# A change to a kernel

A Trainium2 kernel in raw Bass. Each change is traced through the code before it is run; then its result is given, and at the end why.

## The inputs

From the reference program:

~~~python
kernel_name = 'mk_metaformer_d1_conv_nchw512_r2_175e06'
~~~

The reference program's inputs, by name, type and shape:

~~~text
x: float32 [2, 256, 32, 32]
L0_conv_q_w1: float32 [128, 256]
L0_conv_q_g1: float32 [128]
L0_conv_q_b1: float32 [128]
L0_conv_q_w2: float32 [128, 128]
L0_conv_q_g2: float32 [128]
L0_conv_q_b2: float32 [128]
L0_conv_k_w1: float32 [128, 512]
L0_conv_k_g1: float32 [128]
L0_conv_k_b1: float32 [128]
L0_conv_k_w2: float32 [128, 128]
L0_conv_k_g2: float32 [128]
L0_conv_k_b2: float32 [128]
L0_conv_v_w: float32 [128, 512]
L0_conv_v_g: float32 [128]
L0_conv_v_b: float32 [128]
L0_conv_o_w: float32 [256, 128]
L0_conv_o_g: float32 [256]
L0_conv_o_b: float32 [256]
L0_ffn_Wg: float32 [256, 8]
L0_ffn_W1: float32 [8, 256, 1024]
L0_ffn_b1: float32 [8, 1024]
L0_ffn_W2: float32 [8, 1024, 256]
L0_ffn_b2: float32 [8, 256]
~~~

## The kernel

This version passes the check below. Parts that the changes do not touch are left out, as marked.

~~~python
from contextlib import ExitStack
import concourse.bass as bass
from concourse import mybir
F32 = mybir.dt.float32
F32R = mybir.dt.float32r
I32 = mybir.dt.int32
U32 = mybir.dt.uint32
ALU = mybir.AluOpType
ACT = mybir.ActivationFunctionType
AX = mybir.AxisListType
P = 128
B, C, N = 2, 256, 1024
TC = 128
KC = C // P
TOK = B * N
NBLK = TOK // P
UNIT = 512
UNITS = TOK // UNIT
BLKU = UNIT // P
E, H = 8, 1024
HJ = H // P
MBLK = TOK // P
LEAST = 2
BLOCKS = 2 * TOK // P + LEAST * E
TMAX = BLOCKS // 2
WIDE = 3
TILE = WIDE * P
TILES = TMAX + 3
SLOTS = TILES * WIDE
HALF = NBLK // 2
ROW = C + E
RING = 4
WCOLS = KC * H + HJ * C
PIECE = WCOLS // HJ
SCALE = float(TC) ** -0.5
CHAN_EPS, TOK_EPS, GATE_EPS = 1e-6, 1e-5, 1e-6
def metaformer_kernel(nc, x_tok_d, q1_d, q2_d, k1_d, k2_d, v_d, o_d, aff_d, og_d, ob_d,
                      wg_d, w1_d, b1_d, w2_d, b2_d, out_d):
    ctx = ExitStack()
    with ctx:
        def sb(name, shape, dt=F32, stack=ctx):
            return stack.enter_context(nc.sbuf_tensor(name, shape, dt))
        def sem(name):
            return ctx.enter_context(nc.semaphore(name))
        xs_d = nc.dram_tensor("xn_rows", (TOK, ROW), F32, kind="Internal").ap()
# ... lines 46 to 69 left out
        x1 = sb("x1", [P, NBLK, C])
# ... lines 71 to 110 left out
        b2b = sb("b2b", [P, E * C], stack=s_t)
        sb("pad", [P, 4 * TOK + 2 * NBLK * TC + 2 * N - (RING + 2 * HJ + 2 * KC) * TILE - E * C], stack=s_t)
        score_next = sb("score_next", [P, WIDE, E])
        score = sb("score", [P, WIDE, E])
# ... lines 115 to 123 left out
        y_sum = sb("y_sum", [P, WIDE, C], stack=s_y2)
        y_out = sb("y_out", [P, WIDE, C], stack=s_y2)
# ... lines 126 to 164 left out
        before = sb("before", [P, 2, E + 1])
# ... lines 166 to 172 left out
        flags = sb("flags", [1, E])
        bounds = sb("bounds", [1, 2, E], I32)
        pos3 = sb("pos3", [P, 2, HALF, E])
        posf = sb("posf", [P, 2, HALF])
# ... lines 177 to 183 left out
        slot_t = sb("slot_t", [P, P])
        empty = sb("empty", [P, TILES, WIDE])
        row_in = sb("row_in", [P, TILES, WIDE], U32)
        row_out = sb("row_out", [P, TILES, WIDE], U32)
        idx_in = sb("idx_in", [P, WIDE], U32)
        idx_out = sb("idx_out", [P, WIDE], U32)
        banks = ctx.enter_context(nc.psum_tensor("banks", [P, 8, 512], F32))
        x_loaded = [sem(f"x_loaded{u}") for u in range(UNITS)]
        wq_loaded = sem("wq_loaded")
        conv_loaded = sem("conv_loaded")
        bias_loaded = sem("bias_loaded")
        w_loaded = [sem(f"w_loaded{i}") for i in range(2)]
        consts_made = sem("consts_made")
# ... lines 197 to 266 left out
        x_split = sem("x_split")
        l1_ready = sem("l1_ready")
        gelu_done = sem("gelu_done")
        h_split = sem("h_split")
        l2_done = sem("l2_done")
        y_taken = sem("y_taken")
        y_weighted = sem("y_weighted")
        y_free = sem("y_free")
        scores_kept = sem("scores_kept")
        y_added = sem("y_added")
        gathers_begun = sem("gathers_begun")
        scores_begun = sem("scores_begun")
        scores_moved = sem("scores_moved")
        adds_begun = sem("adds_begun")
        whi_done = sem("whi_done")
        w_split = sem("w_split")
        block = ctx.enter_context(nc.Block())
        PROJ = ([(kind, b + i) for b in (0, 2) for kind in ("q1", "q2") for i in range(2)]
                + [(kind, b + i) for b in (0, 2) for kind, i in
                   (("k1", 0), ("v", 0), ("k1", 1), ("v", 1), ("k2", 0), ("k2", 1))])
        AT = {item: n for n, item in enumerate(PROJ)}
        GROUPS = NBLK // BLKU
        CTX_BANK = [6, 6, 6, 0]
        O_BANK = [7, 7, 7, 7, 1, 2, 3, 1]
        XT_BANK = [7, 7, 7, 5, 6, 7, 0, 5]
        LG_BANK, RANK_BANK, INV_BANK, TABLE_BANK = (4, 3), (2, 1), 6, 7
        TURN_BANK = [4, 6, 4, 6]
        DVE_NORMS = 2
        POOL_HOTS = 6
        O_STEP = [9, 10, 14, 15]
        def expert_bounds(eng, e):
            word = eng.value_load(bounds[0:1, 0, e:e + 1], min_val=4, max_val=4 * TMAX + 3)
            return word // 4, word % 4 // 2, word % 2
        def load_expert(sp, e):
            raw = w_raw[e % 2]
            sp.dma_start(raw[:, 0:KC * H].rearrange("p (k h) -> p k h", k=KC),
                         w1_d[e].rearrange("(k p) h -> p k h", p=P)).then_inc(w_loaded[e % 2], 16)
            sp.dma_start(raw[:, KC * H:].rearrange("p (j d) -> p j d", j=HJ),
                         w2_d[e].rearrange("(j p) d -> p j d", p=P)).then_inc(w_loaded[e % 2], 16)
        @block.sync
        def _(sp):
            def load_rows(u):
                sp.dma_start(x1[:, u * BLKU:(u + 1) * BLKU, :],
                             x_tok_d[u * UNIT:(u + 1) * UNIT, :].rearrange("(p j) c -> p j c", j=BLKU)
                             ).then_inc(x_loaded[u], 16)
            load_rows(0)
            load_rows(1)
            sp.dma_start(w_q1[:, :, :], q1_d.rearrange("(k p) o -> p k o", p=P)).then_inc(wq_loaded, 16)
            load_rows(2)
            load_rows(3)
            sp.dma_start(w_q2[:, :], q2_d).then_inc(wq_loaded, 16)
            sp.dma_start(aff[:, :], aff_d).then_inc(wq_loaded, 16)
            for dst, src in ((w_k1, k1_d), (w_v, v_d), (w_g, wg_d)):
                sp.dma_start(dst[:, :, :], src.rearrange("(k p) o -> p k o", p=P)).then_inc(conv_loaded, 16)
            for dst, src in ((w_k2, k2_d), (w_o, o_d),
                             (og, og_d.partition_broadcast(P)), (ob, ob_d.partition_broadcast(P))):
                sp.dma_start(dst[:, :], src).then_inc(conv_loaded, 16)
            sp.dma_start(b1t[:, :], b1_d).then_inc(bias_loaded, 16)
            load_expert(sp, 0)
            sp.wait_ge(pv_ready, GROUPS)
            sp.dma_start(b2b[:, :], b2_d.partition_broadcast(P)).then_inc(bias_loaded, 16)
            def store_rows(half):
                sp.wait_ge(xn2_ready, (4, 12)[half])
                sp.wait_ge(xn2_more, 4)
                sp.wait_ge(scores_ready, half + 1)
                sp.dma_start(xs_d[half * HALF * P:(half + 1) * HALF * P, :]
                             .rearrange("(u p j) c -> p u (j c)", p=P, j=BLKU),
                             xn2[:, half * HALF:(half + 1) * HALF, :].rearrange("p (u j) c -> p u (j c)", j=BLKU)
                             ).then_inc(xs_stored, 16)
            store_rows(0)
            sp.wait_ge(x1_ready, NBLK)
            sp.dma_start(out_d[0:TOK, :].rearrange("(u p j) c -> p u (j c)", p=P, j=BLKU),
                         x1[:, :, :].rearrange("p (u j) c -> p u (j c)", j=BLKU)).then_inc(x1_stored, 16)
            store_rows(1)
            sp.wait_ge(lg_ready, NBLK // 2)
            load_expert(sp, 1)
            for e in range(2, E):
                sp.wait_ge(w_split, HJ * (e - 1))
                if e == 2:
                    sp.wait_ge(x_gathered, 16 * WIDE)
                load_expert(sp, e)
        @block.gpsimd
        def _(pool):
# ... lines 350 to 371 left out
            pool.affine_select(out=own[:, :], in_=own[:, :], compare_op=ALU.is_ge, fill=0.0, base=MBLK - 1,
                               pattern=[[MBLK, E]], channel_multiplier=-1).then_inc(consts_made, 1)
            pool.iota(run[0][:, :], [[TOK, E]], base=0, channel_multiplier=0, **io).then_inc(consts_made, 1)
            pool.iota(token_id[:, :].rearrange("p (u j) -> p u j", j=BLKU), [[UNIT, UNITS], [1, BLKU]], base=1,
                      channel_multiplier=BLKU, **io).then_inc(consts_made, 1)
            pool.iota(spare_row[:, :, :],
                      [[0, TILES], [P, WIDE]], base=TOK + 1, channel_multiplier=1, **io).then_inc(consts_made, 1)
            def row_norm(u):
                pool.wait_ge(rstd_ready, u + 1)
                for i in range(u * BLKU + DVE_NORMS, (u + 1) * BLKU):
                    pool.tensor_scalar(xn2[:, i, 0:C], x1[:, i, :], mv1[:, i, 0:1], rstd1[:, i:i + 1],
                                       ALU.subtract, ALU.mult).then_inc(normed_more, 1)
            for u in range(UNITS):
                row_norm(u)
            pool.dma_start(out_d[TOK:TOK + TILE, :].rearrange("(i p) c -> p i c", p=P),
                           x1[:, 0:WIDE, :]).then_inc(y_added, 16)
            steps = [0]
            def then(ins):
                steps[0] += 1
                ins.then_inc(newton_step, 1)
                pool.wait_ge(newton_step, steps[0])
            def inverse_std(g):
# ... lines 394 to 396 left out
                for _ in range(3):
                    then(pool.tensor_tensor(rt[:, c], y, rhv[:, c], ALU.mult))
                    then(pool.tensor_tensor(rt[:, c], rt[:, c], y, ALU.mult))
                    then(pool.tensor_scalar(rt[:, c], rt[:, c], 1.5, None, ALU.add))
                    then(pool.tensor_tensor(y, rt[:, c], y, ALU.mult))
                pool.tensor_tensor(nmr[:, c], nmean[:, c], y, ALU.mult).then_inc(nmr_ready, 1)
            def token_norm(g):
                pool.wait_ge(nmr_ready, g + 1)
                for i in range(g * BLKU + 2, (g + 1) * BLKU):
                    pool.tensor_scalar(xn2[:, i, 0:C], x1[:, i, :], rstd_i[:, i:i + 1].bitcast(F32), nmr[:, i:i + 1],
                                       ALU.mult, ALU.add).then_inc(xn2_more, 1)
            def expert_scores(half):
                pool.wait_ge(norm_ready, half + 1)
# ... lines 410 to 413 left out
                pool.tensor_tensor(xn2[:, half * HALF:(half + 1) * HALF, C:], scored[:, 0, :, :], scored[:, 1, :, :],
                                   ALU.add).then_inc(scores_ready, 1)
            def row_hots(half):
                pool.wait_ge(rq_ready, half + 1)
                if half:
                    pool.wait_ge(inv_ready, half)
                for i in range(POOL_HOTS):
                    pool.tensor_scalar(hot_r[:, 0, i, :], iota_r[:, :], rf[:, 0, i:i + 1], None, ALU.is_equal
                                       ).then_inc(hot_r_ready, 1)
# ... lines 423 to 429 left out
            def gather(n):
                pool.tensor_copy(idx_in[:, :], row_in[:, bass.ds(n, 1), :].rearrange("p a w -> p (a w)")
                                 ).then_inc(idx_in_set, 1)
                pool.wait_ge(idx_in_set, n + 1)
                pool.sem_inc(gathers_begun, 1)
                for i in range(WIDE):
                    pool.indirect_dma_start(xg[:, i, :], None, xs_d,
                                            bass.IndirectOffsetOnAxis(ap=idx_in[:, i:i + 1], axis=0)
                                            ).then_inc(x_gathered, 16)
            def keep_scores(n):
                pool.wait_ge(x_gathered, (n + 1) * (16 * WIDE))
                pool.sem_inc(scores_begun, 1)
                pool.tensor_copy(score_next[:, :, :], xg[:, :, C:]).then_inc(scores_kept, 1)
            def move_scores(n):
                pool.wait_ge(scores_kept, n + 1)
                pool.sem_inc(scores_begun, 1)
                pool.tensor_copy(score[:, :, :], score_next[:, :, :]).then_inc(scores_moved, 1)
            pool.wait_ge(slots_ready, 1)
            pool.wait_ge(xs_stored, 32)
            gather(0)
            pool.wait_ge(bounds_ready, 2)
            t0, odd0 = 0, 0
            keep_scores(0)
            move_scores(0)
            pool.wait_ge(xg_turned, 1)
            gather(1)
            pool.wait_ge(slots_ready, 2)
            pool.wait_ge(x1_stored, 16)
            def tile(t, e, block, width):
                pool.wait_ge(scores_moved, t + 1)
                keep_scores(t + 1)
                pool.wait_ge(scores_kept, t + 2)
                pool.wait_ge(xg_turned, t + 2)
                gather(t + 2)
                pool.wait_ge(y_added, block * 16 + 16)
                pool.tensor_copy(idx_out[:, :], row_out[:, bass.ds(t, 1), :].rearrange("p a w -> p (a w)")
                                 ).then_inc(idx_out_set, 1)
                pool.wait_ge(idx_out_set, t + 1)
                pool.sem_inc(y_free, 1)
                pool.wait_ge(y_weighted, t + 2)
                pool.sem_inc(adds_begun, 1)
                for i in range(width):
                    pool.indirect_dma_start(out_d, bass.IndirectOffsetOnAxis(ap=idx_out[:, i:i + 1], axis=0),
                                            y_out[:, i, :], None, compute_op=ALU.add).then_inc(y_added, 16)
                move_scores(t + 1)
            for e in range(E):
                t1, odd, more = expert_bounds(pool, e)
                odd1 = pool.value_load(bounds[0:1, 1, e:e + 1], min_val=0, max_val=E)
                with pool.If(odd):
                    tile(t0, e, t0 * 2 + odd0, WIDE)
                with pool.Else():
                    tile(t0, e, t0 * 2 + odd0, 2)
                with pool.If(more):
                    with pool.Fori(t0 + 1, t1) as t:
                        tile(t, e, t * 2 + odd1, 2)
                t0 = t1
                odd0 = odd1
            pool.wait_ge(y_added, t1 * 32 + odd1 * 16 + 16)
            pool.wait_ge(x_gathered, (t1 + 2) * (16 * WIDE))
        @block.scalar
        def _(act):
            act.wait_ge(consts_made, 13)
            act.activation(warm[:, :], eps_c[:, :], ACT.Sqrt)
            def root(u):
                act.wait_ge(var_ready, BLKU * (u + 1))
                act.activation(rstd1[:, u * BLKU:(u + 1) * BLKU], mv1[:, u * BLKU:(u + 1) * BLKU, 1], ACT.Sqrt,
                               bias=eps_c[:, :]).then_inc(std_ready, 1)
            def channels(u):
                act.wait_ge(xn_turned, u + 1)
                act.activation(x_cn[:, :, u * UNIT:(u + 1) * UNIT], banks[:, TURN_BANK[u]:TURN_BANK[u] + 2, :],
                               ACT.Copy).then_inc(xcn_ready, 1)
            def take(kind, u):
# ... lines 502 to 504 left out
                if u >= 2:
                    if kind in ("q1", "k1"):
                        act.wait_ge(proj_ready, AT[kind[0] + "2", u - 2] + 1)
                    elif kind == "v":
                        act.wait_ge(vt_ready, u - 1)
                    else:
                        act.wait_ge(q_split if kind == "q2" else k_split, u - 1)
                dst = {"q1": q1r, "q2": q2r, "k1": k1r, "k2": k2r, "v": vr}[kind][u % 2]
                g = {"q1": 0, "q2": 2, "k1": 4, "k2": 6, "v": 8}[kind]
# ... lines 514 to 516 left out
            def vt_high(u):
                act.wait_ge(vt_ready, u + 1)
                act.activation(vt[u // 2][0][:, u % 2 * BLKU:(u % 2 + 1) * BLKU, :],
                               banks[:, 5 + u % 2, :].rearrange("p (i c) -> p i c", i=BLKU), ACT.Copy
                               ).then_inc(vt_hi_done, 1)
# ... lines 522 to 554 left out
            def exp_row(r):
                act.wait_ge(rmax_ready, r + 1)
                if r >= 2:
                    act.wait_ge(t_ready, 2 * (r - 1))
                act.activation(prob[r % 2][:, :].rearrange("p (h m) -> p h m", h=2),
                               banks[:, 2 * (r % 2):2 * (r % 2) + 2, :], ACT.Exp, bias=rneg[:, r:r + 1], scale=SCALE,
                               accum_out=rsum[:, r:r + 1]).then_inc(exp_done, 1)
# ... lines 562 to 570 left out
            def ctx_high(g):
                act.wait_ge(pv_ready, g + 1)
                if g:
                    act.wait_ge(o_ready, 2 * g)
                act.activation(ctx_hi[:, :], banks[:, CTX_BANK[g], :], ACT.Copy).then_inc(ctx_hi_done, 1)
            def token_norm(g):
                act.wait_ge(nmr_ready, g + 1)
                for i in range(g * BLKU, (g + 1) * BLKU if g >= 2 else g * BLKU + 2):
                    act.activation(xn2[:, i, 0:C], x1[:, i, :], ACT.Identity, bias=nmr[:, i:i + 1],
                                   scale=rstd_i[:, i:i + 1].bitcast(F32)).then_inc(xn2_ready, 1)
            def xt_copy(i):
                act.wait_ge(xt_ready, i + 1)
                act.activation(xt2[:, 2 * i:2 * i + 2, :, :],
                               banks[:, XT_BANK[i], :].rearrange("p (i k n) -> p i k n", i=2, k=KC), ACT.Copy
                               ).then_inc(xt_copied, 1)
            def gate_exp(half):
                act.wait_ge(shifted, 2 * half + 2)
                if half:
                    act.wait_ge(norm_ready, half)
                act.activation(gate[:, :, :], low[:, :, :], ACT.Exp).then_inc(expd, 1)
            def w_high(k):
                act.wait_ge(pv_ready, GROUPS)
                act.wait_ge(w_loaded[0], 32)
                c = slice(k * PIECE, (k + 1) * PIECE)
                act.activation(w_hi[0][:, c], w_raw[0][:, c], ACT.Copy).then_inc(whi_done, 1)
# ... lines 596 to 643 left out
            row_hots(1)
            act.wait_ge(inv_ready, 2)
            act.activation(slot_t[:, :], banks[:, INV_BANK, 0:P], ACT.Copy).then_inc(inv_taken, 1)
            act.activation(warm[:, :], eps_c[:, :], ACT.Gelu)
            def x_high(n):
                act.wait_ge(xg_turned, n + 1)
                act.activation(x_hi[:, :, :], banks[:, 6:8, 0:TILE], ACT.Copy
                               ).then_inc(xhi_done, 1)
            def tile(t, e, width, split):
                w = width * P
                for j in range(HJ):
                    act.wait_ge(l1_ready, t * HJ + (j + 1))
                    act.wait_ge(h_split, t * HJ + (j + 1))
                    bias = b1t[:, e * HJ + j:e * HJ + j + 1]
                    act.activation(h_raw[j % RING][:, 0:w], banks[:, j % RING, 0:w], ACT.Gelu, bias=bias)
                    act.wait_ge(l2_done, t * HJ + (j + 1))
                    act.activation(h_hi[:, j, 0:w], banks[:, j % RING, 0:w], ACT.Gelu, bias=bias
                                   ).then_inc(gelu_done, 1)
                    if split and e + 1 < E:
                        if j == 0:
                            act.wait_ge(w_loaded[(e + 1) % 2], 32 * ((e + 1) // 2 + 1))
                            act.wait_ge(l2_done, t * HJ + HJ)
                        c = slice(j * PIECE, (j + 1) * PIECE)
                        if j == HJ - 1:
                            x_high(t + 1)
                        act.activation(w_hi[(e + 1) % 2][:, c], w_raw[(e + 1) % 2][:, c], ACT.Copy
                                       ).then_inc(whi_done, 1)
                if not (split and e + 1 < E):
                    x_high(t + 1)
            act.sem_inc(gelu_done, RING)
            act.wait_ge(bounds_ready, 2)
            experts = [expert_bounds(act, e) for e in range(E)]
            t0 = 0
            x_high(0)
            act.wait_ge(bias_loaded, 32)
            for e in range(E):
                t1, odd, more = experts[e]
                with act.If(odd):
                    tile(t0, e, WIDE, True)
                with act.Else():
                    tile(t0, e, 2, True)
                with act.If(more):
                    with act.Fori(t0 + 1, t1) as t:
                        tile(t, e, 2, False)
                t0 = t1
        @block.vector
        def _(dve):
            steps = [0]
            def then(ins):
                steps[0] += 1
                ins.then_inc(dve_step, 1)
                dve.wait_ge(dve_step, steps[0])
# ... lines 696 to 700 left out
            then(dve.tensor_tensor(k_col[:, :], k_f[:, 0:1], k_f[:, 1:2], ALU.add))
            dve.tensor_scalar(k_one[:, :], k_f[:, 0:1], 1.0, None, ALU.add).then_inc(dve_step, 1)
            steps[0] += 1
            then(dve.tensor_scalar(k_move[:, :], k_col[:, :], -1.0, 2.0, ALU.mult, ALU.add))
            def row_stats(u):
                dve.wait_ge(x_loaded[u], 16)
                for i in range(u * BLKU, (u + 1) * BLKU):
                    dve.bn_stats(bst1[:, i, :], x1[:, i, :]).then_inc(dve_step, 1)
                steps[0] += BLKU
                for n, i in enumerate(range(u * BLKU, (u + 1) * BLKU)):
                    dve.wait_ge(dve_step, steps[0] - BLKU + n + 1)
                    dve.bn_aggr(mv1[:, i, :], bst1[:, i, :]).then_inc(var_ready, 1)
            def row_norm(u):
                c = rstd1[:, u * BLKU:(u + 1) * BLKU]
                dve.wait_ge(std_ready, u + 1)
                dve.reciprocal(c, c).then_inc(rstd_ready, 1)
                dve.wait_ge(rstd_ready, u + 1)
                for i in range(u * BLKU, u * BLKU + DVE_NORMS):
                    dve.tensor_scalar(xn2[:, i, 0:C], x1[:, i, :], mv1[:, i, 0:1], rstd1[:, i:i + 1],
                                      ALU.subtract, ALU.mult).then_inc(normed, 1)
            def global_max(b):
                dve.wait_ge(xcn_ready, 2 * b + 2)
                then(dve.tensor_reduce(gmax[:, b, :], x_cn[:, :, b * N:(b + 1) * N], AX.X, ALU.max))
                dve.tensor_scalar(gmax[:, b, :], gmax[:, b, :], -1.0, None, ALU.mult).then_inc(gmax_ready, 1)
            def global_vector(b):
                dve.wait_ge(gexp_ready, KC * (b + 1))
# ... lines 727 to 732 left out
            def global_bias(b):
                dve.wait_ge(gproj_ready, b + 1)
                dve.tensor_scalar(kbias[:, b:b + 1], banks[:, 4, 2 * b:2 * b + 1], aff[:, 4:5], aff[:, 5:6],
                                  ALU.mult, ALU.add).then_inc(dve_step, 1)
                dve.tensor_scalar(vbias[:, b:b + 1], banks[:, 4, 2 * b + 1:2 * b + 2], aff[:, 8:9], aff[:, 9:10],
                                  ALU.mult, ALU.add).then_inc(gbias_ready, 1)
                steps[0] += 1
            def split(kind, u, raw, done):
                hi, lo = qk[u // 2][0:2] if kind == "q2" else qk[u // 2][2:4]
                dve.wait_ge(proj_out, AT[kind, u] + 1)
                c = slice(u % 2 * UNIT, (u % 2 + 1) * UNIT)
                then(dve.tensor_copy(hi[:, c], raw[u % 2][:, :]))
                dve.tensor_tensor(lo[:, c], raw[u % 2][:, :], hi[:, c].bitcast(F32), ALU.subtract).then_inc(done, 1)
            def vt_low(u):
                dve.wait_ge(vt_hi_done, u + 1)
                c = slice(u % 2 * BLKU, (u % 2 + 1) * BLKU)
                hi, lo = vt[u // 2]
                dve.tensor_tensor(lo[:, c, :], banks[:, 5 + u % 2, :].rearrange("p (i c) -> p i c", i=BLKU),
                                  hi[:, c, :].bitcast(F32), ALU.subtract).then_inc(vt_split, 1)
            def row_max(r):
                dve.wait_ge(s_ready, r + 1)
                then(dve.tensor_reduce(rmax[:, r:r + 1], banks[:, 2 * (r % 2):2 * (r % 2) + 2, :], AX.XY, ALU.max))
                dve.tensor_scalar(rneg[:, r:r + 1], rmax[:, r:r + 1], -SCALE, None, ALU.mult).then_inc(rmax_ready, 1)
            for u in range(UNITS):
                row_stats(u)
# ... lines 758 to 798 left out
            def out_rows(n):
# ... lines 800 to 804 left out
                for k in (2 * n, 2 * n + 1):
                    dve.wait_ge(x1_ready, k + 1)
                    dve.bn_stats(bst[:, k, :], x1[:, k, :]).then_inc(dve_step, 1)
                steps[0] += 2
                dve.wait_ge(dve_step, steps[0])
# ... lines 810 to 815 left out
            def guess_std(g):
                c = slice(g * BLKU, (g + 1) * BLKU)
                dve.tensor_scalar(nmean[:, c], mv[:, c, 0], -1.0, None, ALU.mult).then_inc(dve_step, 1)
                steps[0] += 1
                then(dve.tensor_scalar(rv[:, c], mv[:, c, 1], TOK_EPS, None, ALU.add))
                dve.tensor_scalar(rhv[:, c], rv[:, c], -0.5, None, ALU.mult).then_inc(dve_step, 1)
                steps[0] += 1
                then(dve.tensor_scalar(ri0[:, c], rv[:, c].bitcast(I32), 1, None, ALU.logical_shift_right))
# ... lines 824 to 827 left out
            def route_gates(half):
# ... lines 829 to 849 left out
                dve.tensor_tensor(sel[:, :, :].rearrange("p e i -> p i e"), hot_e[:, 0, :, :], hot_e[:, 1, :, :],
                                  ALU.add).then_inc(sel_ready, 1)
                dve.wait_ge(expd, half + 1)
                then(dve.tensor_reduce(g1[:, :], gate[:, :, 0:E], AX.X, ALU.add))
# ... lines 854 to 858 left out
            def route_ranks(half):
# ... lines 860 to 871 left out
                dve.tensor_tensor(rank[:, :, :], incl[:, :, :], bank[:, 0:E * HALF].rearrange("p (e i) -> p e i", e=E),
                                  ALU.add).then_inc(rank_taken, 1)
                dve.wait_ge(rank_taken, half + 1)
                then(dve.tensor_tensor(pos3[:, :, :, :], hot_e[:, :, :, :],
# ... lines 876 to 883 left out
                dve.wait_ge(rq_ready, half + 1)
                dve.tensor_scalar(r_neg[:, :], rf[:, 1, :], -1.0, None, ALU.mult).then_inc(r_neg_ready, 1)
            def column_hot(half, n):
                k, i = divmod(n, HALF)
                b = half * HALF + i
                dve.tensor_scalar(hot_q[:, k, i, :], iota_r[:, :], qf[:, k, i:i + 1], token_id[:, b:b + 1],
                                  ALU.is_equal, ALU.mult).then_inc(hot_q_ready, 1)
            def hots(half, last):
# ... lines 892 to 894 left out
                for i in range(POOL_HOTS, HALF):
                    dve.tensor_scalar(hot_r[:, 0, i, :], iota_r[:, :], rf[:, 0, i:i + 1], None, ALU.is_equal
                                      ).then_inc(hot_r_rest, 1)
                for n in range(last):
                    column_hot(half, n)
            def meanwhile(ins, n):
                steps[0] += 1
                ins.then_inc(dve_step, 1)
                column_hot(1, n)
                dve.wait_ge(dve_step, steps[0])
            dve.wait_ge(y_added, 16)
            def context_low(g):
                dve.wait_ge(ctx_hi_done, g + 1)
                dve.tensor_tensor(ctx_lo[:, :], banks[:, CTX_BANK[g], :], ctx_hi[:, :].bitcast(F32),
                                  ALU.subtract).then_inc(ctx_split, 1)
            for step in range(NBLK + 1):
                if step < NBLK:
                    row_max(step)
# ... lines 913 to 955 left out
            meanwhile(dve.tensor_scalar(col_q[:, :], col_z[:, :], col_a[:, :], k_col[:, :], ALU.add, ALU.add), 15)
            dve.tensor_scalar(place[:, :], iota_r[:, 0:SLOTS], col_q[:, :], None, ALU.is_equal
                              ).then_inc(place_ready, 1)
            then(dve.tensor_scalar(many[:, :], parts[0:1, 0, 1:], 1.0, None, ALU.is_gt))
            then(dve.scalar_tensor_tensor(flags[:, :], parts[0:1, 1, 1:], 2.0, many[:, :], ALU.mult, ALU.add))
            dve.scalar_tensor_tensor(bounds[:, 0, :], before[0:1, 0, 1:], 4.0, flags[:, :], ALU.mult, ALU.add
                                     ).then_inc(bounds_ready, 1)
            dve.tensor_copy(bounds[:, 1, :], before[0:1, 1, 1:]).then_inc(bounds_ready, 1)
            dve.wait_ge(table_ready, 1)
            table = banks[:, TABLE_BANK, 0:SLOTS].rearrange("p (t w) -> p t w", w=WIDE)
            dve.tensor_scalar(row_in[:, :, :], table, -1.0, 0.0, ALU.add, ALU.max).then_inc(slots_ready, 1)
            then(dve.scalar_tensor_tensor(empty[:, :, :], table, 0.0, spare_row[:, :, :], ALU.is_equal, ALU.mult))
            dve.scalar_tensor_tensor(row_out[:, :, :], table, -1.0, empty[:, :, :], ALU.add, ALU.add
                                     ).then_inc(slots_ready, 1)
            for k in range(HJ):
                c = slice(k * PIECE, (k + 1) * PIECE)
                dve.wait_ge(whi_done, k + 1)
                dve.tensor_tensor(w_lo[0][:, c], w_raw[0][:, c], w_hi[0][:, c].bitcast(F32),
                                  ALU.subtract).then_inc(w_split, 1)
            dve.wait_ge(bounds_ready, 2)
            experts = [expert_bounds(dve, e) for e in range(E)]
            def x_low(n):
                dve.wait_ge(xhi_done, n + 1)
                dve.tensor_tensor(x_lo[:, :, :], banks[:, 6:8, 0:TILE], x_hi[:, :, :].bitcast(F32),
                                  ALU.subtract).then_inc(x_split, 1)
            def tile(t, e, width, split):
                w = width * P
                for j in range(HJ):
                    dve.wait_ge(gelu_done, t * HJ + (j + 1 + RING))
                    dve.wait_ge(l2_done, t * HJ + (j + 1))
                    dve.tensor_tensor(h_lo[:, j, 0:w], h_raw[j % RING][:, 0:w], h_hi[:, j, 0:w].bitcast(F32),
                                      ALU.subtract).then_inc(h_split, 1)
                    if split and e + 1 < E:
                        c = slice(j * PIECE, (j + 1) * PIECE)
                        if j == HJ - 1:
                            x_low(t + 1)
                        dve.wait_ge(whi_done, HJ * (e + 1) + j + 1)
                        dve.tensor_tensor(w_lo[(e + 1) % 2][:, c], w_raw[(e + 1) % 2][:, c],
                                          w_hi[(e + 1) % 2][:, c].bitcast(F32), ALU.subtract).then_inc(w_split, 1)
                if not (split and e + 1 < E):
                    x_low(t + 1)
                dve.wait_ge(l2_done, t * HJ + 2 * HJ)
                dve.wait_ge(y_weighted, t + 1)
                for i in range(width):
                    ins = dve.tensor_tensor(y_sum[:, i, :], banks[:, 4 + i % 2, i // 2 * C:(i // 2 + 1) * C],
                                            b2b[:, e * C:(e + 1) * C], ALU.add)
                ins.then_inc(y_taken, 1)
                dve.wait_ge(y_free, t + 1)
                dve.wait_ge(scores_moved, t + 1)
                dve.wait_ge(y_taken, t + 2)
                for i in range(width):
                    ins = dve.tensor_scalar(y_out[:, i, :], y_sum[:, i, :], score[:, i, e:e + 1], None, ALU.mult)
                ins.then_inc(y_weighted, 1)
            dve.sem_inc(h_split, RING)
            dve.sem_inc(y_taken, 1)
            dve.sem_inc(y_weighted, 1)
            t0 = 0
            x_low(0)
            dve.wait_ge(bias_loaded, 32)
            for e in range(E):
                t1, odd, more = experts[e]
                with dve.If(odd):
                    tile(t0, e, WIDE, True)
                with dve.Else():
                    tile(t0, e, 2, True)
                with dve.If(more):
                    with dve.Fori(t0 + 1, t1) as t:
                        tile(t, e, 2, False)
                t0 = t1
        @block.tensor
        def _(pe):
            def product3(out, a_hi, a_lo, b_hi, b_lo, start, stop):
                pe.matmul(out, a_hi, b_hi, start=start, stop=False)
                pe.matmul(out, a_hi, b_lo, start=False, stop=False)
                return pe.matmul(out, a_lo, b_hi, start=False, stop=stop)
            pe.wait_ge(ones_made, 1)
            for _ in range(9):
                pe.matmul(banks[:, 7, 0:P], ones[:, :], ones[:, :], start=True, stop=True)
            pe.wait_ge(consts_made, 13)
            def turn_rows(u):
                if u >= 2:
                    pe.wait_ge(xcn_ready, u - 1)
                for j in range(BLKU):
                    if j < DVE_NORMS:
                        pe.wait_ge(normed, DVE_NORMS * u + j + 1)
                    else:
                        pe.wait_ge(normed_more, (BLKU - DVE_NORMS) * u + j - DVE_NORMS + 1)
                    for k in range(KC):
# ... lines 1044 to 1267 left out
            pe.wait_ge(place_ready, 1)
            pe.matmul(banks[:, TABLE_BANK, 0:SLOTS], slot_t[:, :], place[:, :], start=True, stop=True
                      ).then_inc(table_ready, 1)
            def turn_x(n):
                pe.wait_ge(x_gathered, (n + 1) * (16 * WIDE))
                for i in range(WIDE):
                    for k in range(KC):
                        ins = pe.transpose(banks[:, 6 + k, i * P:(i + 1) * P], xg[:, i, k * P:(k + 1) * P],
                                           ident[:, :])
                ins.then_inc(xg_turned, 1)
            def layer1(t, e, j, width):
                pe.wait_ge(gelu_done, t * HJ + (j + 1))
                w = width * P
                for k in range(KC):
                    c = slice(k * H + j * P, k * H + (j + 1) * P)
                    ins = product3(banks[:, j % RING, 0:w], w_hi[e % 2][:, c], w_lo[e % 2][:, c], x_hi[:, k, 0:w],
                                   x_lo[:, k, 0:w], k == 0, k == KC - 1)
                ins.then_inc(l1_ready, 1)
            def layer2(t, e, j, width):
                pe.wait_ge(h_split, t * HJ + (j + 1 + RING))
                if j == 0:
                    pe.wait_ge(y_taken, t + 1)
                c = slice(KC * H + j * C, KC * H + (j + 1) * C)
                for i in range(width):
                    r = slice(i * P, (i + 1) * P)
                    out = banks[:, 4 + i % 2, i // 2 * C:(i // 2 + 1) * C]
                    pe.matmul(out, h_hi[:, j, r], w_hi[e % 2][:, c], start=j == 0 and i < 2, stop=False,
                              skip_group_check=width == WIDE)
                    pe.matmul(out, h_hi[:, j, r], w_lo[e % 2][:, c], start=False, stop=False,
                              skip_group_check=width == WIDE)
                    ins = pe.matmul(out, h_lo[:, j, r], w_hi[e % 2][:, c], start=False, stop=j == HJ - 1,
                                    skip_group_check=width == WIDE)
                ins.then_inc(l2_done, 1)
            def tile(t, e, width, new):
                pe.wait_ge(x_split, t + 1)
                if new:
                    pe.wait_ge(w_split, HJ * e + HJ // 2)
                for j in range(RING):
                    layer1(t, e, j, width)
                if new:
                    pe.wait_ge(w_split, HJ * (e + 1))
                for j in range(RING, HJ):
                    layer2(t, e, j - RING, width)
                    layer1(t, e, j, width)
                turn_x(t + 1)
                for j in range(HJ - RING, HJ):
                    layer2(t, e, j, width)
            pe.sem_inc(l2_done, HJ)
            pe.wait_ge(slots_ready, 2)
            for _ in range(10):
                pe.matmul(banks[:, 0, 0:P], ones[:, :], ones[:, :], start=True, stop=True)
            pe.wait_ge(bounds_ready, 2)
            t0 = 0
            turn_x(0)
            for _ in range(8):
                pe.matmul(banks[:, 0, 0:P], ones[:, :], ones[:, :], start=True, stop=True)
            for e in range(E):
                t1, odd, more = expert_bounds(pe, e)
                with pe.If(odd):
                    tile(t0, e, WIDE, True)
                with pe.Else():
                    tile(t0, e, 2, True)
                with pe.If(more):
                    with pe.Fori(t0 + 1, t1) as t:
                        tile(t, e, 2, False)
                t0 = t1
def kernel(**inputs):
    import numpy as np
    import concourse.bacc as bacc
    from concourse.bass_utils import run_bass_kernel_spmd
    a = {k.replace("L0_conv_", "").replace("L0_ffn_", ""): np.asarray(v) for k, v in inputs.items()}
    x = a["x"]
    shape = x.shape
    cn = np.ascontiguousarray(x.reshape(B, C, N))
    tok = np.ascontiguousarray(cn.transpose(0, 2, 1).reshape(TOK, C))
    aff = np.stack([a[n] for n in ("q_g1", "q_b1", "q_g2", "q_b2", "k_g1", "k_b1", "k_g2", "k_b2", "v_g", "v_b")],
                   axis=1)
    arrays = dict(
        x_tok=tok, q1=a["q_w1"].T, q2=a["q_w2"].T, k1=a["k_w1"].T, k2=a["k_w2"].T, v=a["v_w"].T,
        o=a["o_w"].T, aff=aff, og=a["o_g"], ob=a["o_b"], wg=a["Wg"], w1=a["W1"],
        b1=a["b1"].reshape(E, HJ, P).transpose(2, 0, 1).reshape(P, E * HJ), w2=a["W2"],
        b2=a["b2"].reshape(E * C))
    arrays = {f"in_{k}": np.ascontiguousarray(v) for k, v in arrays.items()}
    nc = bacc.Bacc("TRN2", target_bir_lowering=False, num_devices=1)
    args = [nc.dram_tensor(k, v.shape, mybir.dt.from_np(v.dtype), kind="ExternalInput").ap()
            for k, v in arrays.items()]
    out = nc.dram_tensor("out_rows", (TOK + TILE, C), F32, kind="ExternalOutput").ap()
    metaformer_kernel(nc, *args, out)
    rows = run_bass_kernel_spmd(nc, [arrays], core_ids=[0]).results[0]["out_rows"][:TOK]
    return np.ascontiguousarray(rows.reshape(B, N, C).transpose(0, 2, 1)).reshape(shape)
~~~

## The check

Each version is built for the chip and then run in the instruction-level simulator with its race detector on. The run must end, and the outputs must be finite and agree with the reference within bounds. A version can fail by a data race, a semaphore race, a deadlock, NaN or inf, wrong values, a read of memory that it has not written, or a refusal by the build. The simulator fills memory that was never written with NaN and refuses most reads of bytes that still belong to an earlier tile.

## Change 1, to the kernel above

~~~diff
--- before.py
+++ after.py
@@ -187,6 +187,7 @@
         row_out = sb("row_out", [P, TILES, WIDE], U32)
         idx_in = sb("idx_in", [P, WIDE], U32)
         idx_out = sb("idx_out", [P, WIDE], U32)
+        idx_third = sb("idx_third", [P, 1], U32)
         banks = ctx.enter_context(nc.psum_tensor("banks", [P, 8, 512], F32))
         x_loaded = [sem(f"x_loaded{u}") for u in range(UNITS)]
         wq_loaded = sem("wq_loaded")
@@ -278,6 +279,12 @@
         scores_begun = sem("scores_begun")
         scores_moved = sem("scores_moved")
         adds_begun = sem("adds_begun")
+        third_done = sem("third_done")
+        third_taken = sem("third_taken")
+        third_free = sem("third_free")
+        third_weighted = sem("third_weighted")
+        third_added = sem("third_added")
+        idx_third_set = sem("idx_third_set")
         whi_done = sem("whi_done")
         w_split = sem("w_split")
         block = ctx.enter_context(nc.Block())
@@ -383,8 +390,9 @@
                                        ALU.subtract, ALU.mult).then_inc(normed_more, 1)
             for u in range(UNITS):
                 row_norm(u)
-            pool.dma_start(out_d[TOK:TOK + TILE, :].rearrange("(i p) c -> p i c", p=P),
-                           x1[:, 0:WIDE, :]).then_inc(y_added, 16)
+            pool.dma_start(out_d[TOK:TOK + 2 * P, :].rearrange("(i p) c -> p i c", p=P),
+                           x1[:, 0:2, :]).then_inc(y_added, 16)
+            pool.dma_start(out_d[TOK + 2 * P:TOK + TILE, :], x1[:, 2, :]).then_inc(third_added, 16)
             steps = [0]
             def then(ins):
                 steps[0] += 1
@@ -455,20 +463,31 @@
             gather(1)
             pool.wait_ge(slots_ready, 2)
             pool.wait_ge(x1_stored, 16)
-            def tile(t, e, block, width):
+            def tile(t, wides):
                 pool.wait_ge(scores_moved, t + 1)
                 keep_scores(t + 1)
                 pool.wait_ge(scores_kept, t + 2)
+                if wides is not None:
+                    pool.wait_ge(third_added, wides * 16 + 16)
+                    pool.tensor_copy(idx_third[:, :], row_out[:, bass.ds(t, 1), 2:3].rearrange("p a w -> p (a w)")
+                                     ).then_inc(idx_third_set, 1)
+                    pool.wait_ge(idx_third_set, wides + 1)
+                    pool.sem_inc(third_free, 1)
                 pool.wait_ge(xg_turned, t + 2)
                 gather(t + 2)
-                pool.wait_ge(y_added, block * 16 + 16)
+                pool.wait_ge(y_added, t * 32 + 16)
                 pool.tensor_copy(idx_out[:, :], row_out[:, bass.ds(t, 1), :].rearrange("p a w -> p (a w)")
                                  ).then_inc(idx_out_set, 1)
                 pool.wait_ge(idx_out_set, t + 1)
                 pool.sem_inc(y_free, 1)
+                if wides is not None:
+                    pool.wait_ge(third_weighted, wides + 2)
+                    pool.sem_inc(adds_begun, 1)
+                    pool.indirect_dma_start(out_d, bass.IndirectOffsetOnAxis(ap=idx_third[:, :], axis=0),
+                                            y_out[:, 2, :], None, compute_op=ALU.add).then_inc(third_added, 16)
                 pool.wait_ge(y_weighted, t + 2)
                 pool.sem_inc(adds_begun, 1)
-                for i in range(width):
+                for i in range(2):
                     pool.indirect_dma_start(out_d, bass.IndirectOffsetOnAxis(ap=idx_out[:, i:i + 1], axis=0),
                                             y_out[:, i, :], None, compute_op=ALU.add).then_inc(y_added, 16)
                 move_scores(t + 1)
@@ -476,15 +495,16 @@
                 t1, odd, more = expert_bounds(pool, e)
                 odd1 = pool.value_load(bounds[0:1, 1, e:e + 1], min_val=0, max_val=E)
                 with pool.If(odd):
-                    tile(t0, e, t0 * 2 + odd0, WIDE)
+                    tile(t0, odd0)
                 with pool.Else():
-                    tile(t0, e, t0 * 2 + odd0, 2)
+                    tile(t0, None)
                 with pool.If(more):
                     with pool.Fori(t0 + 1, t1) as t:
-                        tile(t, e, t * 2 + odd1, 2)
+                        tile(t, None)
                 t0 = t1
                 odd0 = odd1
-            pool.wait_ge(y_added, t1 * 32 + odd1 * 16 + 16)
+            pool.wait_ge(y_added, t1 * 32 + 16)
+            pool.wait_ge(third_added, odd1 * 16 + 16)
             pool.wait_ge(x_gathered, (t1 + 2) * (16 * WIDE))
         @block.scalar
         def _(act):
@@ -647,11 +667,15 @@
             act.activation(warm[:, :], eps_c[:, :], ACT.Gelu)
             def x_high(n):
                 act.wait_ge(xg_turned, n + 1)
+                if not (isinstance(n, int) and n == 0):
+                    act.wait_ge(l1_ready, n * HJ)
                 act.activation(x_hi[:, :, :], banks[:, 6:8, 0:TILE], ACT.Copy
                                ).then_inc(xhi_done, 1)
             def tile(t, e, width, split):
                 w = width * P
                 for j in range(HJ):
+                    if j == HJ - 1:
+                        x_high(t + 1)
                     act.wait_ge(l1_ready, t * HJ + (j + 1))
                     act.wait_ge(h_split, t * HJ + (j + 1))
                     bias = b1t[:, e * HJ + j:e * HJ + j + 1]
@@ -664,12 +688,8 @@
                             act.wait_ge(w_loaded[(e + 1) % 2], 32 * ((e + 1) // 2 + 1))
                             act.wait_ge(l2_done, t * HJ + HJ)
                         c = slice(j * PIECE, (j + 1) * PIECE)
-                        if j == HJ - 1:
-                            x_high(t + 1)
                         act.activation(w_hi[(e + 1) % 2][:, c], w_raw[(e + 1) % 2][:, c], ACT.Copy
                                        ).then_inc(whi_done, 1)
-                if not (split and e + 1 < E):
-                    x_high(t + 1)
             act.sem_inc(gelu_done, RING)
             act.wait_ge(bounds_ready, 2)
             experts = [expert_bounds(act, e) for e in range(E)]
@@ -903,6 +923,7 @@
                 column_hot(1, n)
                 dve.wait_ge(dve_step, steps[0])
             dve.wait_ge(y_added, 16)
+            dve.wait_ge(third_added, 16)
             def context_low(g):
                 dve.wait_ge(ctx_hi_done, g + 1)
                 dve.tensor_tensor(ctx_lo[:, :], banks[:, CTX_BANK[g], :], ctx_hi[:, :].bitcast(F32),
@@ -974,54 +995,75 @@
                                   ALU.subtract).then_inc(w_split, 1)
             dve.wait_ge(bounds_ready, 2)
             experts = [expert_bounds(dve, e) for e in range(E)]
+            wides = [dve.value_load(bounds[0:1, 1, e:e + 1], min_val=0, max_val=E) for e in range(E)]
             def x_low(n):
                 dve.wait_ge(xhi_done, n + 1)
                 dve.tensor_tensor(x_lo[:, :, :], banks[:, 6:8, 0:TILE], x_hi[:, :, :].bitcast(F32),
                                   ALU.subtract).then_inc(x_split, 1)
-            def tile(t, e, width, split):
-                w = width * P
+            def y_summed(t, e):
+                dve.wait_ge(l2_done, t * HJ + 2 * HJ)
+                dve.wait_ge(y_weighted, t + 1)
+                for i in range(2):
+                    ins = dve.tensor_tensor(y_sum[:, i, :], banks[:, 4 + i, 0:C], b2b[:, e * C:(e + 1) * C], ALU.add)
+                ins.then_inc(y_taken, 1)
+            def y_scaled(t, e):
+                dve.wait_ge(y_free, t + 1)
+                dve.wait_ge(scores_moved, t + 1)
+                dve.wait_ge(y_taken, t + 2)
+                for i in range(2):
+                    ins = dve.tensor_scalar(y_out[:, i, :], y_sum[:, i, :], score[:, i, e:e + 1], None, ALU.mult)
+                ins.then_inc(y_weighted, 1)
+            def third(t, e, wides):
+                dve.wait_ge(third_done, wides + 1)
+                dve.wait_ge(third_weighted, wides + 1)
+                dve.tensor_tensor(y_sum[:, 2, :], banks[:, 4, C:2 * C], b2b[:, e * C:(e + 1) * C], ALU.add
+                                  ).then_inc(third_taken, 1)
+                dve.wait_ge(third_free, wides + 1)
+                dve.wait_ge(scores_moved, t + 1)
+                dve.wait_ge(third_taken, wides + 1)
+                dve.tensor_scalar(y_out[:, 2, :], y_sum[:, 2, :], score[:, 2, e:e + 1], None, ALU.mult
+                                  ).then_inc(third_weighted, 1)
+            def tile(t, e, before, wides, split):
+                w = (2 if wides is None else WIDE) * P
+                if before is not None:
+                    y_summed(t - 1, before)
                 for j in range(HJ):
+                    if j == HJ - 1:
+                        x_low(t + 1)
                     dve.wait_ge(gelu_done, t * HJ + (j + 1 + RING))
                     dve.wait_ge(l2_done, t * HJ + (j + 1))
                     dve.tensor_tensor(h_lo[:, j, 0:w], h_raw[j % RING][:, 0:w], h_hi[:, j, 0:w].bitcast(F32),
                                       ALU.subtract).then_inc(h_split, 1)
                     if split and e + 1 < E:
                         c = slice(j * PIECE, (j + 1) * PIECE)
-                        if j == HJ - 1:
-                            x_low(t + 1)
                         dve.wait_ge(whi_done, HJ * (e + 1) + j + 1)
                         dve.tensor_tensor(w_lo[(e + 1) % 2][:, c], w_raw[(e + 1) % 2][:, c],
                                           w_hi[(e + 1) % 2][:, c].bitcast(F32), ALU.subtract).then_inc(w_split, 1)
-                if not (split and e + 1 < E):
-                    x_low(t + 1)
-                dve.wait_ge(l2_done, t * HJ + 2 * HJ)
-                dve.wait_ge(y_weighted, t + 1)
-                for i in range(width):
-                    ins = dve.tensor_tensor(y_sum[:, i, :], banks[:, 4 + i % 2, i // 2 * C:(i // 2 + 1) * C],
-                                            b2b[:, e * C:(e + 1) * C], ALU.add)
-                ins.then_inc(y_taken, 1)
-                dve.wait_ge(y_free, t + 1)
-                dve.wait_ge(scores_moved, t + 1)
-                dve.wait_ge(y_taken, t + 2)
-                for i in range(width):
-                    ins = dve.tensor_scalar(y_out[:, i, :], y_sum[:, i, :], score[:, i, e:e + 1], None, ALU.mult)
-                ins.then_inc(y_weighted, 1)
+                    if j == 1 and before is not None:
+                        y_scaled(t - 1, before)
+                if wides is not None:
+                    third(t, e, wides)
             dve.sem_inc(h_split, RING)
+            dve.sem_inc(third_weighted, 1)
             dve.sem_inc(y_taken, 1)
             dve.sem_inc(y_weighted, 1)
-            t0 = 0
+            t0, odd0 = 0, 0
             x_low(0)
             dve.wait_ge(bias_loaded, 32)
             for e in range(E):
                 t1, odd, more = experts[e]
+                prior = e - 1 if e else None
                 with dve.If(odd):
-                    tile(t0, e, WIDE, True)
+                    tile(t0, e, prior, odd0, True)
                 with dve.Else():
-                    tile(t0, e, 2, True)
+                    tile(t0, e, prior, None, True)
                 with dve.If(more):
                     with dve.Fori(t0 + 1, t1) as t:
-                        tile(t, e, 2, False)
+                        tile(t, e, e, None, False)
                 t0 = t1
+                odd0 = wides[e]
+            y_summed(t0 - 1, E - 1)
+            y_scaled(t0 - 1, E - 1)
         @block.tensor
         def _(pe):
             def product3(out, a_hi, a_lo, b_hi, b_lo, start, stop):
@@ -1283,54 +1325,75 @@
                     ins = product3(banks[:, j % RING, 0:w], w_hi[e % 2][:, c], w_lo[e % 2][:, c], x_hi[:, k, 0:w],
                                    x_lo[:, k, 0:w], k == 0, k == KC - 1)
                 ins.then_inc(l1_ready, 1)
-            def layer2(t, e, j, width):
+            def layer2(t, e, j, blocks):
                 pe.wait_ge(h_split, t * HJ + (j + 1 + RING))
                 if j == 0:
                     pe.wait_ge(y_taken, t + 1)
                 c = slice(KC * H + j * C, KC * H + (j + 1) * C)
-                for i in range(width):
+                for i in blocks:
                     r = slice(i * P, (i + 1) * P)
                     out = banks[:, 4 + i % 2, i // 2 * C:(i // 2 + 1) * C]
                     pe.matmul(out, h_hi[:, j, r], w_hi[e % 2][:, c], start=j == 0 and i < 2, stop=False,
-                              skip_group_check=width == WIDE)
+                              skip_group_check=True)
                     pe.matmul(out, h_hi[:, j, r], w_lo[e % 2][:, c], start=False, stop=False,
-                              skip_group_check=width == WIDE)
+                              skip_group_check=True)
                     ins = pe.matmul(out, h_lo[:, j, r], w_hi[e % 2][:, c], start=False, stop=j == HJ - 1,
-                                    skip_group_check=width == WIDE)
-                ins.then_inc(l2_done, 1)
-            def tile(t, e, width, new):
+                                    skip_group_check=True)
+                if blocks == (2,) and j == HJ - 1:
+                    ins.then_inc(third_done, 1)
+                elif 0 in blocks:
+                    ins.then_inc(l2_done, 1)
+            def tile(t, e, wides, before):
+                width = 2 if wides is None else WIDE
+                new = before != e
                 pe.wait_ge(x_split, t + 1)
                 if new:
                     pe.wait_ge(w_split, HJ * e + HJ // 2)
-                for j in range(RING):
+                layer1(t, e, 0, width)
+                if before is not None:
+                    layer2(t - 1, before, HJ - 1, (0, 1))
+                for j in range(1, RING):
                     layer1(t, e, j, width)
                 if new:
                     pe.wait_ge(w_split, HJ * (e + 1))
                 for j in range(RING, HJ):
-                    layer2(t, e, j - RING, width)
+                    if j == HJ - 1:
+                        turn_x(t + 1)
                     layer1(t, e, j, width)
-                turn_x(t + 1)
-                for j in range(HJ - RING, HJ):
-                    layer2(t, e, j, width)
+                    layer2(t, e, j - RING, tuple(range(width)))
+                for j in range(HJ - RING, HJ - 2):
+                    layer2(t, e, j, tuple(range(width)))
+                if wides is None:
+                    layer2(t, e, HJ - 2, (0, 1))
+                else:
+                    layer2(t, e, HJ - 2, (2,))
+                    layer2(t, e, HJ - 1, (2,))
+                    layer2(t, e, HJ - 2, (1,))
+                    pe.wait_ge(third_taken, wides + 1)
+                    layer2(t, e, HJ - 2, (0,))
             pe.sem_inc(l2_done, HJ)
             pe.wait_ge(slots_ready, 2)
             for _ in range(10):
                 pe.matmul(banks[:, 0, 0:P], ones[:, :], ones[:, :], start=True, stop=True)
             pe.wait_ge(bounds_ready, 2)
-            t0 = 0
+            t0, odd0 = 0, 0
             turn_x(0)
             for _ in range(8):
                 pe.matmul(banks[:, 0, 0:P], ones[:, :], ones[:, :], start=True, stop=True)
             for e in range(E):
                 t1, odd, more = expert_bounds(pe, e)
+                odd1 = pe.value_load(bounds[0:1, 1, e:e + 1], min_val=0, max_val=E)
+                before = e - 1 if e else None
                 with pe.If(odd):
-                    tile(t0, e, WIDE, True)
+                    tile(t0, e, odd0, before)
                 with pe.Else():
-                    tile(t0, e, 2, True)
+                    tile(t0, e, None, before)
                 with pe.If(more):
                     with pe.Fori(t0 + 1, t1) as t:
-                        tile(t, e, 2, False)
+                        tile(t, e, None, e)
                 t0 = t1
+                odd0 = odd1
+            layer2(t0 - 1, E - 1, HJ - 1, (0, 1))
 def kernel(**inputs):
     import numpy as np
     import concourse.bacc as bacc
~~~

### Trace

1. The diff, in order.
- `idx_third` [P,1] U32 in SBUF, and six semaphores: `third_done`, `third_taken`, `third_free`, `third_weighted`, `third_added`, `idx_third_set`.
- Pool: the spare-row DMA is split (rows TOK..TOK+256 on `y_added`, the last 128 on `third_added`). `tile(t, wides)` adds block 2 through `idx_third`, `y_out[:,2]` and `third_added`; `y_added` now counts 32 per tile. The final waits follow.
- ACT: `x_high(t+1)` moves to the head of j=7 and gains a wait on `l1_ready`.
- DVE: a second wait before x1 is overwritten; `wides` loads; `y_summed` and `y_scaled` of tile t-1 run inside tile t; `third` handles bank 4 columns C:2C; `x_low` moves up.
- PE: `layer2` takes a tuple of blocks; j=7 of blocks (0,1) is deferred into the next tile; `turn_x(t+1)` precedes layer1(7); a wide tile finishes block 2 early; a last `layer2` follows the loop.

2. Counting `l2_done`. It starts at HJ=8. Only calls whose tuple contains 0 increment it. In a wide tile, (2,) at j=6 gives nothing, (2,) at j=7 gives `third_done`, (1,) gives nothing, and (0,) at j=6 gives one. Each tile thus gives seven, plus one from the deferred j=7. For t=0 the count is 15 after the tile and 16 after layer2(0,7) in tile 1. `y_summed(0)` waits for 0*8+16=16. For tile t the wait is 8t+16, which is the deferred matmul. The count agrees.

3. Can tile 1 stall at its start? DVE begins with `y_summed(0)`, waiting for 16. PE first needs `x_split` 2, supplied by `x_low(1)` at j=7 of DVE tile 0, and `w_split`, also from the previous tile. layer1(1,0) needs `gelu_done` 9 of 4+8=12. layer2(0,7) needs `h_split` 0+8+4=12, which is 4+8. All of these precede `y_summed(0)` in DVE order, so there is no cycle.

4. `y_taken` starts at 1. `y_summed(t-1)` makes it t+1, and PE waits t+1 at layer2(t,0). `y_scaled(t-1)` waits (t-1)+2=t+1. Banks 4 and 5 are not written between the deferred j=7 and that wait, so no bank is shared by PE and DVE there. At t=0 the initial 1 suffices.

5. Do `h_hi` and the weights survive the deferral? ACT writes `h_hi[:,7]` of tile t after `l2_done` 8t+8, which includes layer2(t-1,7). `w_hi[(e+1)%2]`, still read as expert e-1's weights by that deferred call, is rewritten after `act.wait_ge(l2_done, t * HJ + HJ)`, again 8t+8. DVE writes `w_lo` only after `whi_done`. The skill's TensorE page says matmuls complete in program order, so the one increment covers the calls before it.

6. Early `x_high`. `x_hi` is read by layer1(t,0..7), and the new wait is `l1_ready` (t+1)*8, the end of layer1(t,7). PE gets there: `turn_x(t+1)` needs gather(t+1), issued in Pool tile t-1, and layer1(t,7) needs `gelu_done` 8t+8, which is gelu j=3. ACT has issued gelu 0 to 6 before it blocks, so there is no cycle. Banks 6 and 7 are rewritten only after `x_split` t+1, when `x_low(t)` has read them. `x_high(0)` skips the wait legitimately; x_high(1) gets the int 1 and waits for 8.

7. Bank 4 in a wide tile. After (2,) at j=7, PE works on block 1 in bank 5, then waits `third_taken` wides+1 before block 0 in bank 4. DVE reads bank 4 after `third_done` wides+1. By the skill's PSUM rules, same-bank access by two engines must be separated, and it is. At j=0 the order is 0, 1, 2: block 0's `start` clears bank 4's bits and block 2 overwrites its own columns without `start`. No later `start` falls in that bank until the next j=0, after both reads.

8. Does `third` deadlock? It waits `third_free`, incremented by Pool tile t after `scores_moved` t+1. That comes from move_scores(t) in Pool tile t-1, after `y_weighted` t+1, which is y_scaled(t-1) at j=1 of DVE tile t, before `third`. y_scaled(t-1) waits `y_free` t, incremented before Pool tile t-1 blocks on its weighted waits. No cycle. `third_weighted` starts at 1; DVE waits wides+1 and Pool wides+2. The counts fit `odd0`, the number of earlier wide tiles.

9. Score and output buffers. `score` is overwritten by move_scores(t+1) after `y_weighted` t+2 and, for a wide tile, `third_weighted`. `y_out[:,0:2]` is reused after `y_added` t*32+16: the first spare DMA gives 16 and each tile 32. `y_out[:,2]` and `idx_third` are reused after `third_added` wides*16+16, the same form. `idx_third` is written by a Pool copy that is awaited before its DMA. `xg` is overwritten after both `scores_kept` t+2 and `xg_turned` t+2.

10. Last trip, T tiles. x_high(T) needs turn_x(T), which needs gather(T) from Pool tile T-2. Pool tile T-1 issues gather(T+1), and the final wait is (T+1+1)*48. PE's final `layer2` and DVE's final `y_summed` and `y_scaled` supply Pool's `y_weighted` T+1. All ends meet.

11. Are the block 2 adds ordered against later adds? `third_added` is awaited by Pool only in the next wide tile and at the end. Expert e+1's adds are gated by `y_added`, which does not count the third DMA. A token routed to both experts can be in e's block 2 and in e+1's blocks 0 and 1. The skill's DMA page warns that an accumulate beside another access of the same bytes can lose an update, and that order on a queue is no completion order. On the printed waits this pair has no completion edge.

12. What softens step 11: both are accumulates issued by Pool on the same software queue. The third is issued before tile t0's pair, whose completion is awaited before any later add is issued. In time the third add therefore has a whole tile to finish, and addition in either order gives the same sum up to rounding. Rows inside one tile are distinct, and spare rows of block 2 lie apart from those of blocks 0 and 1. Whether the detector tracks rows of two indirect accumulates on one queue is not shown; the kernel already kept several in flight together.

13. Remaining places. `row_out[:, ds(t,1), 2:3]` is [P,1] after the rearrange, written before `slots_ready` 2. The `bounds` row 1 loads on PE and DVE follow `bounds_ready` 2. x1 is protected by both DVE waits. `t0 - 1` is at least 0, since the loaded word is at least 4. SBUF grows by one small column.

14. Weighing. The PSUM, SBUF and semaphore counts close, and no cycle appears. The riskiest new access is the block 2 accumulate, closed only in practice by the `y_added` wait on later DMAs of the same queue, with `third_added` closing it formally only at the next wide tile. If it is flagged, the failure is a data race in DRAM. The forecast is a pass, with that reservation.

Verdict before the run: it passes the check (chance of passing: 62 in 100).

### Result

The version passed the check. It also gave the right result on a Trainium2 chip.

## Why change 1 passed

A near version failed with a data race:

~~~text
PsumBankConflict: PSUM bank conflict (core 0): DVE READ(banks) and the earlier PE WRITE(banks) both use PSUM bank 4, partitions 0-31, and nothing orders them: the earlier instruction is PE instruction #719 and engine DVE is only synchronized with PE instructions through #710.
Prior Instruction I-8736 :  PE Matmult out=[dt.float32@banks_set+2048:[[4096, 128], [1, 256]]] in=[dt.float32r@w_hi0_set+3840:[[4096, 128], [1, 256]], dt.float32r@h_lo_set+2688:[[3072, 128], [1, 128]]] start_tensor_calc=False stop_tensor_calc=True tile_size=(128, 128) tile_position=(0, 0) 
[cut]
~~~

From that version to this one (the hunks that bear on the fault; 2 others are left out):

~~~diff
--- before.py
+++ after.py
@@ -1340,6 +1340,10 @@
                     ins = pe.matmul(out, h_lo[:, j, r], w_hi[e % 2][:, c], start=False, stop=j == HJ - 1,
                                     skip_group_check=True)
-                ins.then_inc(third_done if blocks == (2,) else l2_done, 1)
-            def tile(t, e, width, before):
+                if blocks == (2,) and j == HJ - 1:
+                    ins.then_inc(third_done, 1)
+                elif 0 in blocks:
+                    ins.then_inc(l2_done, 1)
+            def tile(t, e, wides, before):
+                width = 2 if wides is None else WIDE
                 new = before != e
                 pe.wait_ge(x_split, t + 1)
@@ -1358,8 +1362,14 @@
                     layer1(t, e, j, width)
                     layer2(t, e, j - RING, tuple(range(width)))
-                for j in range(HJ - RING, HJ - 1):
+                for j in range(HJ - RING, HJ - 2):
                     layer2(t, e, j, tuple(range(width)))
-                if width == WIDE:
+                if wides is None:
+                    layer2(t, e, HJ - 2, (0, 1))
+                else:
+                    layer2(t, e, HJ - 2, (2,))
                     layer2(t, e, HJ - 1, (2,))
+                    layer2(t, e, HJ - 2, (1,))
+                    pe.wait_ge(third_taken, wides + 1)
+                    layer2(t, e, HJ - 2, (0,))
             pe.sem_inc(l2_done, HJ)
             pe.wait_ge(slots_ready, 2)
~~~

The easiest place to break is bank 4 in a wide tile. Block 2 uses its columns `C:2 * C`, block 0 uses `0:C`, and DVE reads block 2 in `third` while PE still owes writes to block 0. The line that keeps it right is `pe.wait_ge(third_taken, wides + 1)`, placed before `layer2(t, e, HJ - 2, (0,))`. Only block 1, in bank 5, runs between `third_done` and that wait.

The near version had no such wait. After `layer2(t, e, HJ - 1, (2,))` PE went on to the next tile: layer1 j=0, then the deferred j=7 of blocks (0, 1). The blamed write fits that. `banks_set+2048` is bank 4, columns 0 to 255; `w_hi0_set+3840` is 2048 + 7*256, so j=7; `h_lo_set+2688` is 7*384, so block 0. If #710 is block 2's last matmul, six layer1 matmuls and three for block 0 end at #719. The message does not name the DVE instruction; it is likely the add in `third`.

The message states the rule: an unordered PE write and DVE read of one bank and partitions are a conflict. The skill's PSUM page adds that disjoint columns of one bank and quadrant still collide.

The trace in hindsight. The forecast was right. Step 7 decided it, by naming the `third_taken` wait before block 0.

Step 11 is false in "no completion edge". The third add is issued before the tile's pair, and the next tile's adds follow `pool.wait_ge(y_added, t * 32 + 16)`, which counts that pair in full. By the skill's DMA page all 16 engines post a software-queue increment, and each is a strongly ordered write that lands after that engine's earlier writes. So the third add has landed too. Step 14 repeats the error in "closed only in practice".

The counts in steps 2 to 10 recompute correctly. Step 12 left the detector's treatment of the adds open; the pass shows that it raised no fault here.

To carry over. When a change lets one engine read part of a PSUM bank early, follow the writer past that point, into the next tile, and check that a wait on the read's completion precedes its next write to any column of that bank.
